# Moving the setup of the constant hidden row, the bias rows and tau to later trips of the pipelined loop

A Trainium2 kernel in raw Bass for eight cores, reviewed for correctness before it was run.

## The reference

~~~python
import numpy as np
import jax
import jax.numpy as jnp
def _softmax(x, axis=-1):
    return jax.nn.softmax(x, axis=axis)
def _gelu(x):
    return jax.nn.gelu(x, approximate=True)
def _silu(x):
    return jax.nn.silu(x)
def _sigmoid(x):
    return jax.nn.sigmoid(x)
def _layernorm(x, axis=-1, eps=1e-5):
    m = jnp.mean(x, axis=axis, keepdims=True)
    v = jnp.var(x, axis=axis, keepdims=True)
    return (x - m) / jnp.sqrt(v + eps)
def _scatter_add(tgt, idx, src, axis=0):
    return tgt.at[idx].add(src)
def _segment_sum(src, seg, n):
    return jax.ops.segment_sum(src, seg, n)
kernel_name = 'mk_sandwich_d1_jaxref_1024_8fa582'
def setup_inputs(seed: int = 0):
    np.random.seed(seed)
    _w = jnp.asarray
    def _L0_attn_setup():
        import jax, jax.numpy as jnp
        import numpy as np
        B, T, C = (4, 4096, 1024)
        key = jax.random.key(seed)
        x = jax.random.normal(key, (B, T, C), dtype=jnp.float32)
        return {'x': x}
    _L0_attn_in = _L0_attn_setup()
    def _L0_ffn_setup():
        import jax, jax.numpy as jnp
        import numpy as np
        B, T, D = (8, 4096, 1024)
        NUM_SLOTS = 64
        TOP_K = 8
        DQ = D // 4
        DH = D // 2
        def _forward(x, slot_init, w1, b1, w2, b2, tau, Wih, Whh, bih, bhh, wq, bq, wk, bk, wv, bv, ln_g, ln_b, wvp, bvp, wo, bo):
            Bx, Tx, Dx = x.shape
            S = jnp.broadcast_to(slot_init[None], (Bx, NUM_SLOTS, Dx)).astype(x.dtype)
            slot_mean = jnp.broadcast_to(S.mean(axis=1, keepdims=True), (Bx, Tx, Dx))
            ctx = jnp.concatenate([x, slot_mean], axis=-1)
            h = jax.nn.gelu(ctx @ w1 + b1, approximate=False)
            route_logits = (h @ w2 + b2) / (jnp.abs(tau) + 0.1)
            topk_vals, topk_idx = jax.lax.top_k(route_logits, TOP_K)
            topk_w = jax.nn.softmax(topk_vals, axis=-1)
            alpha = (jax.nn.one_hot(topk_idx, NUM_SLOTS, dtype=x.dtype) * topk_w[..., None]).sum(axis=-2)
            slot_input = jnp.einsum('bts,btd->bsd', alpha, x)
            denom = alpha.sum(axis=1) + 1e-08
            si = slot_input / denom[..., None]
            gi = si @ Wih.T + bih
            gh = S @ Whh.T + bhh
            i_r, i_z, i_n = jnp.split(gi, 3, axis=-1)
            h_r, h_z, h_n = jnp.split(gh, 3, axis=-1)
            r = jax.nn.sigmoid(i_r + h_r)
            z = jax.nn.sigmoid(i_z + h_z)
            n = jnp.tanh(i_n + r * h_n)
            S_new = (1.0 - z) * n + z * S
            q = S_new @ wq + bq
            k = S_new @ wk + bk
            v = S_new @ wv + bv
            scale = DQ ** (-0.5)
            attn = jax.nn.softmax(jnp.einsum('bsq,btq->bst', q, k) * scale, axis=-1)
            S_comm = jnp.einsum('bst,btd->bsd', attn, v)
            y = S_new + S_comm
            mu = y.mean(axis=-1, keepdims=True)
            var = y.var(axis=-1, keepdims=True)
            y = (y - mu) * jax.lax.rsqrt(var + 1e-05) * ln_g + ln_b
            slot_values = y @ wvp + bvp
            out = jnp.einsum('bts,bsd->btd', alpha, slot_values)
            return out @ wo + bo
        key = jax.random.key(seed)
        ks = jax.random.split(key, 24)
        n = lambda k, shp, s=0.02: jax.random.normal(k, shp, dtype=jnp.float32) * s
        return {'x': jax.random.normal(ks[0], (B, T, D), dtype=jnp.float32), 'slot_init': n(ks[1], (NUM_SLOTS, D)), 'w1': n(ks[2], (2 * D, DH)), 'b1': jnp.zeros((DH,)), 'w2': n(ks[3], (DH, NUM_SLOTS)), 'b2': jnp.zeros((NUM_SLOTS,)), 'tau': jnp.ones((1,)), 'Wih': n(ks[4], (3 * D, D)), 'Whh': n(ks[5], (3 * D, D)), 'bih': jnp.zeros((3 * D,)), 'bhh': jnp.zeros((3 * D,)), 'wq': n(ks[6], (D, DQ)), 'bq': jnp.zeros((DQ,)), 'wk': n(ks[7], (D, DQ)), 'bk': jnp.zeros((DQ,)), 'wv': n(ks[8], (D, D)), 'bv': jnp.zeros((D,)), 'ln_g': jnp.ones((D,)), 'ln_b': jnp.zeros((D,)), 'wvp': n(ks[9], (D, D)), 'bvp': jnp.zeros((D,)), 'wo': n(ks[10], (D, D)), 'bo': jnp.zeros((D,))}
    _L0_ffn_in = _L0_ffn_setup()
    _d = {
        "L0_attn_x": _L0_attn_in["x"],
        "L0_ffn_slot_init": _L0_ffn_in["slot_init"],
        "L0_ffn_w1": _L0_ffn_in["w1"],
        "L0_ffn_b1": _L0_ffn_in["b1"],
        "L0_ffn_w2": _L0_ffn_in["w2"],
        "L0_ffn_b2": _L0_ffn_in["b2"],
        "L0_ffn_tau": _L0_ffn_in["tau"],
        "L0_ffn_Wih": _L0_ffn_in["Wih"],
        "L0_ffn_Whh": _L0_ffn_in["Whh"],
        "L0_ffn_bih": _L0_ffn_in["bih"],
        "L0_ffn_bhh": _L0_ffn_in["bhh"],
        "L0_ffn_wq": _L0_ffn_in["wq"],
        "L0_ffn_bq": _L0_ffn_in["bq"],
        "L0_ffn_wk": _L0_ffn_in["wk"],
        "L0_ffn_bk": _L0_ffn_in["bk"],
        "L0_ffn_wv": _L0_ffn_in["wv"],
        "L0_ffn_bv": _L0_ffn_in["bv"],
        "L0_ffn_ln_g": _L0_ffn_in["ln_g"],
        "L0_ffn_ln_b": _L0_ffn_in["ln_b"],
        "L0_ffn_wvp": _L0_ffn_in["wvp"],
        "L0_ffn_bvp": _L0_ffn_in["bvp"],
        "L0_ffn_wo": _L0_ffn_in["wo"],
        "L0_ffn_bo": _L0_ffn_in["bo"],
    }
    _x0 = _d["L0_attn_x"]
    _d["L0_attn_x"] = jax.random.normal(jax.random.fold_in(jax.random.key(seed), 1), (8, 4096, 1024), dtype=_x0.dtype)
    del _x0
    return _d
def reference(L0_attn_x, L0_ffn_slot_init, L0_ffn_w1, L0_ffn_b1, L0_ffn_w2, L0_ffn_b2, L0_ffn_tau, L0_ffn_Wih, L0_ffn_Whh, L0_ffn_bih, L0_ffn_bhh, L0_ffn_wq, L0_ffn_bq, L0_ffn_wk, L0_ffn_bk, L0_ffn_wv, L0_ffn_bv, L0_ffn_ln_g, L0_ffn_ln_b, L0_ffn_wvp, L0_ffn_bvp, L0_ffn_wo, L0_ffn_bo):
    def _L0_attn_ref(x):
        import jax, jax.numpy as jnp
        import numpy as np
        B, T, C = (4, 4096, 1024)
        t = x.shape[1]
        tril = jnp.tril(jnp.ones((t, t), dtype=x.dtype))
        wei = jnp.where(tril == 0, -jnp.inf, jnp.zeros((t, t), dtype=x.dtype))
        wei = jax.nn.softmax(wei, axis=-1)
        out = jnp.einsum('ts,bsc->btc', wei, x)
        return out
    def _L0_ffn_ref(x, slot_init, w1, b1, w2, b2, tau, Wih, Whh, bih, bhh, wq, bq, wk, bk, wv, bv, ln_g, ln_b, wvp, bvp, wo, bo):
        import jax, jax.numpy as jnp
        import numpy as np
        B, T, D = (8, 4096, 1024)
        NUM_SLOTS = 64
        TOP_K = 8
        DQ = D // 4
        DH = D // 2
        def _forward(x, slot_init, w1, b1, w2, b2, tau, Wih, Whh, bih, bhh, wq, bq, wk, bk, wv, bv, ln_g, ln_b, wvp, bvp, wo, bo):
            Bx, Tx, Dx = x.shape
            S = jnp.broadcast_to(slot_init[None], (Bx, NUM_SLOTS, Dx)).astype(x.dtype)
            slot_mean = jnp.broadcast_to(S.mean(axis=1, keepdims=True), (Bx, Tx, Dx))
            ctx = jnp.concatenate([x, slot_mean], axis=-1)
            h = jax.nn.gelu(ctx @ w1 + b1, approximate=False)
            route_logits = (h @ w2 + b2) / (jnp.abs(tau) + 0.1)
            topk_vals, topk_idx = jax.lax.top_k(route_logits, TOP_K)
            topk_w = jax.nn.softmax(topk_vals, axis=-1)
            alpha = (jax.nn.one_hot(topk_idx, NUM_SLOTS, dtype=x.dtype) * topk_w[..., None]).sum(axis=-2)
            slot_input = jnp.einsum('bts,btd->bsd', alpha, x)
            denom = alpha.sum(axis=1) + 1e-08
            si = slot_input / denom[..., None]
            gi = si @ Wih.T + bih
            gh = S @ Whh.T + bhh
            i_r, i_z, i_n = jnp.split(gi, 3, axis=-1)
            h_r, h_z, h_n = jnp.split(gh, 3, axis=-1)
            r = jax.nn.sigmoid(i_r + h_r)
            z = jax.nn.sigmoid(i_z + h_z)
            n = jnp.tanh(i_n + r * h_n)
            S_new = (1.0 - z) * n + z * S
            q = S_new @ wq + bq
            k = S_new @ wk + bk
            v = S_new @ wv + bv
            scale = DQ ** (-0.5)
            attn = jax.nn.softmax(jnp.einsum('bsq,btq->bst', q, k) * scale, axis=-1)
            S_comm = jnp.einsum('bst,btd->bsd', attn, v)
            y = S_new + S_comm
            mu = y.mean(axis=-1, keepdims=True)
            var = y.var(axis=-1, keepdims=True)
            y = (y - mu) * jax.lax.rsqrt(var + 1e-05) * ln_g + ln_b
            slot_values = y @ wvp + bvp
            out = jnp.einsum('bts,bsd->btd', alpha, slot_values)
            return out @ wo + bo
        return _forward(x, slot_init, w1, b1, w2, b2, tau, Wih, Whh, bih, bhh, wq, bq, wk, bk, wv, bv, ln_g, ln_b, wvp, bvp, wo, bo)
    x = L0_attn_x
    x = x + _layernorm(_L0_attn_ref(_layernorm(x, axis=-1)), axis=-1)
    x = x + _layernorm(_L0_ffn_ref(_layernorm(x, axis=-1), L0_ffn_slot_init, L0_ffn_w1, L0_ffn_b1, L0_ffn_w2, L0_ffn_b2, L0_ffn_tau, L0_ffn_Wih, L0_ffn_Whh, L0_ffn_bih, L0_ffn_bhh, L0_ffn_wq, L0_ffn_bq, L0_ffn_wk, L0_ffn_bk, L0_ffn_wv, L0_ffn_bv, L0_ffn_ln_g, L0_ffn_ln_b, L0_ffn_wvp, L0_ffn_bvp, L0_ffn_wo, L0_ffn_bo), axis=-1)
    return x
~~~

## The kernel before

This version passed the check below.

~~~python
import numpy as np
import ml_dtypes
import concourse.bass as bass
import concourse.mybir as mybir
from concourse.bass_utils import run_bass_kernel_spmd
from contextlib import ExitStack
F32 = mybir.dt.float32
BF16 = mybir.dt.bfloat16
AF = mybir.ActivationFunctionType
OP = mybir.AluOpType
AX = mybir.AxisListType.X
P = 128
NT = 32
NP = NT // 2
D = 1024
H = 512
NS = 64
DQ = 256
EPS = 1e-5
NCORES = 8
NX1 = 5
NX3 = 8
GC = 4
NW = 2
NMID = 4
NSL = NW + NMID
NCHUNK = 52
NG = NCHUNK // GC
ROWS = ("bhr", "bhz", "bhn", "bir", "biz", "bin", "bv", "bvp", "g", "b", "bo")
NROW = 2 * len(ROWS)
SELECT = {"r": ("bhr", "bir"), "z": ("bhz", "biz"), "hn": ("bhn",), "in": ("bin",), "bv": ("bv",),
          "bvp": ("bvp",), "g": ("g",), "b": ("b",), "bo0": 0, "bo1": 1}
NSEL = len(SELECT)
BY_TILE = ("stats", "make_x1", "cumsum", "sq_c", "scale2", "make_x2", "sq_x", "make_x3", "trans",
           "evac_t", "slot_in")
ORDER = [
    ("hidden_b", -2), ("top", -3), ("sq_x", -1), ("stats", 6), ("sq_c", 1), ("shift", -3),
    ("make_x2", 0), ("trans", -2), ("hidden_a", -2), ("exps", -3), ("weigh", -3), ("scale2", 1),
    ("sq_x", 0), ("cumsum", 2), ("make_x3", -1), ("slot_in", -8), ("slot_in", -7), ("make_x1", 3),
    ("make_x2", 1), ("gelu_b", -2), ("evac_t", -2), ("make_x3", 0), ("gelu_a", -2), ("stats", 7),
    ("sq_c", 2), ("scale2", 2), ("trans", -1), ("logits", -2), ("cumsum", 3), ("evac_t", -1),
    ("make_x1", 4),
]
class Lane:
    def __init__(self, sem):
        self.sem = sem
        self.count = 0
        self.ops = []
        self.reached = {}
    def _need(self, need):
        out = []
        for tok in need:
            if tok is None:
                continue
            sem, val = tok
            if self.reached.get(id(sem), 0) < val:
                self.reached[id(sem)] = val
                out.append(tok)
        return out
    def put(self, fn, *need):
        w = self._need(need)
        self.count += 1
        self.ops.append((w, fn, self.sem, 1))
        return (self.sem, self.count)
    def quiet(self, fn, *need):
        self.ops.append((self._need(need), fn, None, 0))
    def dma(self, sem, fn, *need):
        self.ops.append((self._need(need), fn, sem, 16))
        return (sem, 16)
    def wait(self, *need):
        self.ops.append((self._need(need), None, None, 0))
    def play(self, eng):
        for waits, fn, sem, inc in self.ops:
            for s, v in waits:
                eng.wait_ge(s, v)
            if fn is None:
                continue
            ins = fn(eng)
            if sem is not None:
                ins.then_inc(sem, inc)
def _build():
    nc = bass.Bass("TRN2", target_bir_lowering=False)
    def din(name, shp, dt=F32):
        return nc.dram_tensor(name, shp, dt, kind="ExternalInput").ap()
    x_d = din("x", [NT * P, D])
    out_d = nc.dram_tensor("out", [NT * P, D], F32, kind="ExternalOutput").ap()
    w1a_d = din("w1a", [P, 8 * H])
    w1b_d = din("w1b", [P, 8 * H])
    w2_d = din("w2", [P, 4 * NS])
    b1_d = din("b1", [H])
    b2_d = din("b2", [NS])
    tau_d = din("tau", [1])
    st_d = din("slotT", [P, 8 * NS])
    spk_d = din("slotP", [P, H])
    whh_d = din("whh", [3, P, 8 * D])
    wmid_d = din("wmid", [NG, P, GC * D])
    rows_d = din("rows", [NROW, H])
    bqk_d = din("bqk", [P, 4])
    wbf_d = nc.dram_tensor("wbf", [NG, P, GC * D], BF16, kind="Internal").ap()
    cmat_d = din("c_mat", [P, 4 * P], BF16)
    ce2_d = din("c_e2", [P, NT])
    cps_d = din("c_ps", [P, P])
    csel_d = din("c_sel", [NS, NSEL * P], BF16)
    x_r = x_d.rearrange("(j p) c -> p j c", p=P)
    out_r = out_d.rearrange("(j p) c -> p j c", p=P)
    def row(ap, n, parts):
        return ap.rearrange("(o j) -> o j", o=1).broadcast_to((parts, n))
    es = ExitStack()
    with es:
        sbt = lambda name, shp, dt=F32: es.enter_context(nc.sbuf_tensor(name, shp, dt))
        nsem = [0]
        def sem(name):
            nsem[0] += 1
            return es.enter_context(nc.semaphore(f"{name}_{nsem[0]}"))
        PE, DV, AC, PO = (Lane(sem(n)) for n in ("pe", "dv", "ac", "po"))
        SP = Lane(None)
        sb_x = sbt("sb_x", [P, NT * D])
        cmat = sbt("cmat", [P, 4 * P], BF16)
        c_e2 = sbt("ce2", [P, NT])
        alpha = sbt("alpha", [P, NT * NS], BF16)
        gh = sbt("gh", [P, 3 * H])
        sT = sbt("sT", [P, 8 * NS], BF16)
        w2 = sbt("w2_s", [P, 4 * NS], BF16)
        b2b = sbt("b2b", [P, NS])
        mv = sbt("mv", [P, NT * 2])
        nm = sbt("nm", [P, NT])
        r1 = sbt("r1", [P, NT])
        sq = sbt("sqs", [P, NT])
        s2 = sq
        vr = sbt("vr", [P, NT])
        r3 = vr
        half = sbt("half", [P, 4])
        tmp = sbt("tmp", [P, 8])
        smT = sbt("smT", [P, 8], BF16)
        smf = sbt("smf", [P, 8])
        crow = sbt("crow", [P, H], BF16)
        brow = sbt("brow", [NS, H], BF16)
        csel = sbt("csel", [NS, NSEL * P], BF16)
        tau = sbt("tau_s", [P, 1])
        itau = sbt("itau", [P, 1])
        bn6 = sbt("bn6", [P, 24])
        wsl = sbt("wsl", [P, NW * GC * D], BF16)
        tri, upr, one, eye = (cmat[:, k * P:(k + 1) * P] for k in range(4))
        R0 = es.enter_context(nc.psum_tensor("R0", [P, D], F32))
        R1 = es.enter_context(nc.psum_tensor("R1", [P, D], F32))
        R2 = es.enter_context(nc.psum_tensor("R2", [P, D], F32))
        R3 = es.enter_context(nc.psum_tensor("R3", [P, D], F32))
        RR = [R0, R1, R2, R3]
        SI = R2[:, 0:H]
        XB = R2[:, H:D].bitcast(BF16)
        BA = R3[:, 0:H]
        BB = R3[:, H:D]
        ea = ExitStack()
        sba = lambda name, shp, dt=F32: ea.enter_context(nc.sbuf_tensor(name, shp, dt))
        x1b = sba("x1b", [P, NX1 * D], BF16)
        w1a = sba("w1a_s", [P, 8 * H], BF16)
        junk = sba("junk", [P, D], BF16)
        xT = sba("xT", [P, 8 * 2 * P], BF16)
        htb = sba("htb", [P, 4 * 2 * P], BF16)
        x3b = sba("x3b_s", [P, NX3 * D], BF16)
        Lb = sba("Lb", [P, 2 * 4 * NS])
        db = sba("db", [P, 4 * NS])
        eb = db
        m8 = sba("m8", [P, 2 * 32])
        zb = sba("zb", [P, 4])
        rz = sba("rz", [P, 4])
        w1b = x3b[:, 4 * D:4 * D + 8 * H]
        rowf = x3b[0:NS, 3 * D:4 * D].bitcast(F32)
        b1r = Lb[0:NS, 0:H]
        xtail = sb_x[:, 24 * D:32 * D].bitcast(BF16)
        whh_at = (xtail[:, 0:8 * D], xtail[:, 8 * D:16 * D], wsl[:])
        def xs(j):
            return sb_x[:, j * D:(j + 1) * D]
        def x1s(j):
            return x1b[:, (j % NX1) * D:(j % NX1 + 1) * D]
        def x3s(j):
            return x3b[:, (j % NX3) * D:(j % NX3 + 1) * D]
        xTv = xT[:].rearrange("p (c t k) -> p c t k", t=2, k=P)
        kc = SP.dma(sem("c"), lambda s: s.dma_start(out=cmat[:], in_=cmat_d))
        xin = {}
        def load_x(a, n, *need):
            k = SP.dma(sem("x"), lambda s: s.dma_start(
                out=sb_x[:, a * D:(a + n) * D].rearrange("p (j c) -> p j c", c=D),
                in_=x_r[:, a:a + n, :]), *need)
            for j in range(a, a + n):
                xin[j] = k
        def gdma(name, out, in_, *need):
            return PO.dma(sem(name), lambda g: g.dma_start(out=out, in_=in_), *need)
        kst = gdma("st", sT[:], st_d)
        krz0 = PO.put(lambda g: g.memset(rowf, 0.0))
        khalf = PO.put(lambda g: g.memset(half[:], -0.5))
        kcz = PO.put(lambda g: g.memset(crow[:], 0.0))
        kbz = PO.put(lambda g: g.memset(brow[:], 0.0))
        load_x(0, 2)
        ke2 = SP.dma(sem("e2"), lambda s: s.dma_start(out=c_e2[:], in_=ce2_d))
        ktau = SP.dma(sem("tau"), lambda s: s.dma_start(out=tau[:], in_=row(tau_d, 1, P)))
        kb1 = SP.dma(sem("b1"), lambda s: s.dma_start(out=b1r, in_=row(b1_d, H, NS)))
        kb2 = SP.dma(sem("b2"), lambda s: s.dma_start(out=b2b[:], in_=row(b2_d, NS, P)))
        load_x(2, 2)
        krow = [SP.dma(sem("rows"), lambda s, o=o: s.dma_start(out=rowf[o:o + NROW, :], in_=rows_d), krz0)
                for o in (0, 32)]
        ksel = SP.dma(sem("sel"), lambda s: s.dma_start(out=csel[:], in_=csel_d))
        for a in range(4, 24, 2):
            load_x(a, 2)
        kw1a = gdma("w1a", w1a[:], w1a_d, xin[0])
        kw1b = gdma("w1b", w1b, w1b_d)
        kw2 = gdma("w2", w2[:], w2_d)
        kwh = {}
        t = DV.put(lambda v: v.tensor_reduce(smf[:], sT[:].rearrange("p (c s) -> p c s", s=NS),
                                             axis=AX, op=OP.add), kst)
        ksm = DV.put(lambda v: v.tensor_scalar(smT[:], smf[:], 1.0 / NS, None, op0=OP.mult), t)
        kst1, kr1, kx1, kC, kq, ks2, kx2, kv, kr3, kx3 = ({} for _ in range(10))
        kT, kxT, khA, khB, kgA, kgB, kL, kLe, kmx, kd, ke, kal, ksi, kag = ({} for _ in range(14))
        tt = {}
        def stats(j):
            b = bn6[:, (j % 2) * 12:(j % 2) * 12 + 12]
            DV.put(lambda v: v.bn_stats(b[:, 0:6], sb_x[:, j * D:j * D + H]), xin[j])
            t = DV.put(lambda v: v.bn_stats(b[:, 6:12], sb_x[:, j * D + H:(j + 1) * D]))
            kag[j] = DV.put(lambda v: v.bn_aggr(mv[:, 2 * j:2 * j + 2], b), t)
            n = 2 if j in (1, 3) else 4 if j > 3 and j % 4 == 3 else 0
            if not n:
                return
            a = j - n + 1
            mvp = mv[:, 2 * a:2 * j + 2].rearrange("p (t k) -> p t k", k=2)
            kn = DV.put(lambda v: v.tensor_scalar(nm[:, a:j + 1], mvp[:, :, 0], -1.0, None, op0=OP.mult), kag[j])
            t = PO.put(lambda g: g.tensor_scalar(r1[:, a:j + 1], mvp[:, :, 1], EPS, 1.0,
                                                 op0=OP.add, op1=OP.mult), kag[j])
            kr = PO.put(lambda g: g.tensor_tensor(r1[:, a:j + 1], r1[:, a:j + 1], half[:, 0:n],
                                                  op=OP.pow), t, khalf)
            for q in range(a, j + 1):
                kst1[q], kr1[q] = kn, kr
        def make_x1(j):
            kx1[j] = PO.put(lambda g: g.tensor_scalar(x1s(j), xs(j), nm[:, j:j + 1], r1[:, j:j + 1],
                                                      op0=OP.add, op1=OP.mult),
                            kr1[j], kst1[j], kC.get(j - NX1 + 2))
        def cumsum(j):
            R = RR[j % 2]
            first = j < 2
            if j >= 2:
                for h in range(2):
                    PE.quiet(lambda e, h=h: e.matmul(R[:, h * H:(h + 1) * H], upr, x1s(j - 2)[:, h * H:(h + 1) * H],
                                                     start=False, stop=False, skip_group_check=True),
                             kx1[j - 2], kx2[j - 2], kq[j - 2])
            if j >= 1:
                for h in range(2):
                    PE.quiet(lambda e, h=h: e.matmul(R[:, h * H:(h + 1) * H], one, x1s(j - 1)[:, h * H:(h + 1) * H],
                                                     start=(j == 1), stop=False, skip_group_check=True),
                             kx1[j - 1], kc)
            PE.quiet(lambda e: e.matmul(R[:, 0:H], tri, x1s(j)[:, 0:H], start=(j == 0), stop=True,
                                        skip_group_check=True), kx1[j], kc)
            kC[j] = PE.put(lambda e: e.matmul(R[:, H:D], tri, x1s(j)[:, H:D], start=(j == 0), stop=True,
                                              skip_group_check=True))
        def sq_c(j):
            kq[j] = AC.put(lambda a: a.activation(junk[:], RR[j % 2][:], AF.Square, scale=1.0 / 32.0,
                                                  accum_out=sq[:, j:j + 1]), kC[j], tt.get("junk"))
            tt["junk"] = kq[j]
        def scale2(j):
            t = PO.put(lambda g: g.tensor_tensor(s2[:, j:j + 1], sq[:, j:j + 1], c_e2[:, j:j + 1], op=OP.add),
                       kq[j], ke2)
            ks2[j] = PO.put(lambda g: g.tensor_tensor(s2[:, j:j + 1], s2[:, j:j + 1], half[:, 0:1], op=OP.pow), t)
        def make_x2(j):
            kx2[j] = DV.put(lambda v: v.scalar_tensor_tensor(xs(j), RR[j % 2][:], s2[:, j:j + 1], xs(j),
                                                             op0=OP.mult, op1=OP.add), ks2[j], kx1[j])
        def sq_x(j):
            kv[j] = AC.put(lambda a: a.activation(junk[:], xs(j), AF.Square, bias=nm[:, j:j + 1],
                                                  accum_out=vr[:, j:j + 1]), kx2[j], tt.get("junk"))
            tt["junk"] = kv[j]
        def make_x3(j):
            t = PO.put(lambda g: g.tensor_scalar(r3[:, j:j + 1], vr[:, j:j + 1], 1.0 / D, EPS,
                                                 op0=OP.mult, op1=OP.add), kv[j])
            t = PO.put(lambda g: g.tensor_tensor(r3[:, j:j + 1], r3[:, j:j + 1], half[:, 0:1], op=OP.pow), t)
            kx3[j] = PO.put(lambda g: g.tensor_scalar(x3s(j), xs(j), nm[:, j:j + 1], r3[:, j:j + 1],
                                                      op0=OP.add, op1=OP.mult),
                            t, kx2[j], ksi.get(j - NX3), kT.get(j - NX3))
        def trans(j):
            for dc in range(8):
                fn = lambda e, dc=dc: e.transpose(XB[:, dc * P:(dc + 1) * P],
                                                  x3s(j)[:, dc * P:(dc + 1) * P], eye)
                if dc < 7:
                    PE.quiet(fn, kx3[j], kxT.get(j - 1))
                else:
                    kT[j] = PE.put(fn)
        def evac_t(j):
            kxT[j] = DV.put(lambda v: v.tensor_copy(xTv[:, :, j % 2, :],
                                                    XB.rearrange("p (c k) -> p c k", k=P)),
                            kT[j], khA.get(j // 2 - 1), khB.get(j // 2 - 1))
        def hidden(i, bank, jcs, out, *need):
            for q, jc in enumerate(jcs):
                ob = bank[:, q * 2 * P:(q + 1) * 2 * P]
                for dc in range(8):
                    PE.quiet(lambda e, jc=jc, dc=dc, ob=ob, q=q: e.matmul(
                        ob, w1a[:, dc * H + jc * P:dc * H + (jc + 1) * P],
                        xT[:, dc * 2 * P:(dc + 1) * 2 * P], start=(q == 0 and dc == 0), stop=False,
                        skip_group_check=True), kxT[2 * i], kxT[2 * i + 1], kw1a, *need)
                out[i] = PE.put(lambda e, jc=jc, ob=ob: e.matmul(
                    ob, crow[:, jc * P:(jc + 1) * P], one.unsqueeze(1).broadcast_to((P, 2, P)),
                    start=False, stop=True, skip_group_check=True), *kcr)
        def hidden_a(i):
            hidden(i, BA, (0, 1), khA, kLe.get(i - 1))
        def hidden_b(i):
            hidden(i, BB, (2, 3), khB, kgB.get(i - 1), tt.get("ghB"))
        def gelu_a(i):
            kgA[i] = AC.put(lambda a: a.activation(htb[:, 0:H], BA, AF.Gelu), khA[i], kL.get(i - 1))
        def gelu_b(i):
            kgB[i] = AC.put(lambda a: a.activation(htb[:, H:D], BB, AF.Gelu), khB[i], kL.get(i - 1))
        def logits(i):
            for t2 in range(2):
                for jc in range(4):
                    fn = lambda e, t2=t2, jc=jc: e.matmul(
                        BA[:, t2 * NS:(t2 + 1) * NS], htb[:, jc * 2 * P + t2 * P:jc * 2 * P + (t2 + 1) * P],
                        w2[:, jc * NS:(jc + 1) * NS], start=(t2 == 0 and jc == 0), stop=(jc == 3),
                        skip_group_check=True)
                    if t2 == 1 and jc == 3:
                        kL[i] = PE.put(fn)
                    else:
                        PE.quiet(fn, kgA[i], kgB[i], kw2)
        def Lg(k):
            return Lb[:, (k % 2) * 4 * NS:(k % 2 + 1) * 4 * NS]
        def m8g(k, r):
            v = m8[:, (k % 2) * 32:(k % 2 + 1) * 32].rearrange("p (t k) -> p t k", k=8)
            return v[:, :, r:r + 1].broadcast_to((P, 4, NS))
        def by4(ap):
            return ap.rearrange("p (t s) -> p t s", s=NS)
        def top(i):
            k, o = i // 2, (i % 2) * 2 * NS
            lo = Lg(k)[:, o:o + 2 * NS]
            kLe[i] = DV.put(lambda v: v.tensor_tensor(
                lo.rearrange("p (t s) -> p t s", s=NS), BA[:, 0:2 * NS].rearrange("p (t s) -> p t s", s=NS),
                b2b[:].unsqueeze(1).broadcast_to((P, 2, NS)), op=OP.add), kL[i], kb2, kal.get(4 * k - 5))
            for t2 in range(2):
                q = (k % 2) * 32 + (i % 2) * 16 + 8 * t2
                kmx[i] = DV.put(lambda v, t2=t2, q=q: v.max(out=m8[:, q:q + 8], in_=lo[:, t2 * NS:(t2 + 1) * NS]),
                                kLe[i])
        def shift(i):
            if i % 2:
                k = i // 2
                kd[k] = DV.put(lambda v: v.tensor_tensor(by4(db[:]), by4(Lg(k)), m8g(k, 0), op=OP.subtract),
                               kmx[i], ke.get(k - 1))
        def exps(i):
            if i % 2:
                k = i // 2
                AC.quiet(lambda a: a.preload_act_table(AF.Exp))
                ke[k] = AC.put(lambda a: a.activation(eb[:], db[:], AF.Exp, scale=itau[:]), kd[k], kit,
                               kal.get(4 * k - 1))
                if k < NT // 4 - 1:
                    AC.quiet(lambda a: a.preload_act_table(AF.Gelu))
        def weigh(i):
            if i % 2:
                k = i // 2
                m = DV.put(lambda v: v.tensor_tensor(by4(Lg(k)), by4(Lg(k)), m8g(k, 7), op=OP.is_ge), kd[k])
                t = DV.put(lambda v: v.tensor_tensor(eb[:], eb[:], Lg(k), op=OP.mult), ke[k], m)
                t = DV.put(lambda v: v.tensor_reduce(zb[:], by4(eb[:]), axis=AX, op=OP.add), t)
                t = DV.put(lambda v: v.reciprocal(rz[:], zb[:]), t)
                t = DV.put(lambda v: v.tensor_tensor(
                    by4(alpha[:, 4 * k * NS:4 * (k + 1) * NS]), by4(eb[:]),
                    rz[:].unsqueeze(2).broadcast_to((P, 4, NS)), op=OP.mult), t)
                for q in range(4 * k, 4 * k + 4):
                    kal[q] = t
        def slot_in(j):
            for dc in range(8):
                fn = lambda e, dc=dc: e.matmul(SI[:, dc * NS:(dc + 1) * NS], x3s(j)[:, dc * P:(dc + 1) * P],
                                               alpha[:, j * NS:(j + 1) * NS], start=(j == 0 and dc == 0),
                                               stop=(j == NT - 1), skip_group_check=True)
                if dc < 7:
                    PE.quiet(fn, kal[j], kx3[j])
                else:
                    ksi[j] = PE.put(fn)
        kgh = {}
        def add_rows(out, what, first=True, *need):
            k = list(SELECT).index(what)
            return PE.put(lambda e: e.matmul(out, csel[:, k * P:(k + 1) * P], brow[:], start=first, stop=False,
                                             skip_group_check=True), ksel, *kbr, *need)
        def gate_h(g, bank, *need):
            add_rows(bank, ("r", "z", "hn")[g], True, *need)
            for dc in range(8):
                for h in range(2):
                    fn = lambda e, dc=dc, h=h: e.matmul(
                        bank[h * NS:(h + 1) * NS, :], sT[:, dc * NS:(dc + 1) * NS],
                        whh_at[g][:, dc * D + h * H:dc * D + (h + 1) * H], start=False, stop=(dc == 7),
                        skip_group_check=True)
                    if dc == 7 and h == 1:
                        t = PE.put(fn)
                    else:
                        PE.quiet(fn, kwh[g], kst, *need)
            kgh[g] = AC.put(lambda a: a.activation(gh[:, g * H:(g + 1) * H], bank, AF.Identity), t)
            return t
        for dc in range(8):
            fn = lambda e, dc=dc: e.matmul(
                BB[0:NS, :], smT[:, dc:dc + 1].broadcast_to((P, NS)), w1b[:, dc * H:(dc + 1) * H],
                start=(dc == 0), stop=(dc == 7))
            if dc == 7:
                kc0 = PE.put(fn)
            else:
                PE.quiet(fn, kw1b, ksm)
        def const_row():
            t = DV.put(lambda v: v.tensor_tensor(b1r, BB[0:NS, :], b1r, op=OP.add), kc0, kb1)
            a = DV.put(lambda v: v.tensor_copy(crow[0:1, :], b1r[0:1, :]), t, kcz)
            h = DV.put(lambda v: v.tensor_copy(htb[32:33, 0:H], b1r[32:33, :]), t)
            b = DV.put(lambda v: v.tensor_tensor(crow[32:33, :], b1r[32:33, :], htb[32:33, 0:H], op=OP.subtract),
                       h, kcz)
            return a, b
        def bias_rows():
            a = DV.put(lambda v: v.tensor_copy(brow[0:32, :], rowf[0:32, :]), kbz, *krow)
            h = DV.put(lambda v: v.tensor_copy(htb[32:64, H:D], rowf[32:64, :]), *krow)
            b = DV.put(lambda v: v.tensor_tensor(brow[32:64, :], rowf[32:64, :], htb[32:64, H:D], op=OP.subtract),
                       h, kbz)
            return a, b
        def tau_row():
            t = DV.put(lambda v: v.tensor_reduce(tmp[:, 0:1], tau[:], axis=AX, op=OP.max,
                                                 apply_absolute_value=True), ktau)
            t = DV.put(lambda v: v.tensor_scalar(tmp[:, 1:2], tmp[:, 0:1], 0.1, None, op0=OP.add), t)
            return DV.put(lambda v: v.reciprocal(itau[:], tmp[:, 1:2]), t)
        AC.quiet(lambda a: a.preload_act_table(AF.Gelu))
        STAGE = dict(stats=stats, make_x1=make_x1, cumsum=cumsum, sq_c=sq_c, scale2=scale2, make_x2=make_x2,
                     sq_x=sq_x, make_x3=make_x3, trans=trans, evac_t=evac_t, slot_in=slot_in, hidden_a=hidden_a,
                     hidden_b=hidden_b, gelu_a=gelu_a, gelu_b=gelu_b, logits=logits, top=top, shift=shift,
                     exps=exps, weigh=weigh)
        WHH_AT = {1: 0, 3: 1, 5: 2}
        GATE_AT = {5: 0, 8: 1, 11: 2}
        CAST_AT = {8: (2,), 9: (3,), 10: (4,), 11: (5,), 12: (7, 9), 13: (11,), 14: (6,)}
        def slot(g):
            w = g % NSL
            return (wsl[:, w * GC * D:(w + 1) * GC * D] if w < NW else
                    msl[:, (w - NW) * GC * D:(w - NW + 1) * GC * D])
        DN = R1[:, 0:NS]
        def weight_sum(tiles):
            for j in tiles:
                t = PE.put(lambda e, j=j: e.matmul(DN, one, alpha[:, j * NS:(j + 1) * NS], start=(j == 0),
                                                   stop=(j == NT - 1), skip_group_check=True), kal[j], kx2[NT - 1])
            return t
        tw = {}
        kcast = {}
        for i in range(-4, NP + 6):
            if i in GATE_AT:
                g = GATE_AT[i]
                t = gate_h(g, BB, kgB[i - 3])
                tt["ghB"] = kgh[g]
                if g < 2:
                    load_x(24 + 4 * g, 2, t)
                    load_x(26 + 4 * g, 2, t)
                else:
                    tt["slots"] = t
            if i == 0:
                kcr = const_row()
                kit = tau_row()
                kbr = bias_rows()
            if i in WHH_AT:
                g = WHH_AT[i]
                kwh[g] = gdma("whh", whh_at[g], whh_d[g], *((kc0,) if g == 2 else ()))
            if i in CAST_AT:
                for g in CAST_AT[i]:
                    kcast[g] = gdma("cast", wbf_d[g], wmid_d[g])
            if i == 12:
                for g in range(NW):
                    tw[g] = gdma("wm", slot(g), wmid_d[g], tt["slots"])
            if i == NP + 2:
                weight_sum(range(0, NT - 4))
            if i == NP + 3:
                kdn = weight_sum(range(NT - 4, NT))
            for name, off in ORDER:
                n = 2 * i + off if name in BY_TILE else i + off
                if 0 <= n < (NT if name in BY_TILE else NP):
                    STAGE[name](n)
        ea.close()
        em = ExitStack()
        sbm = lambda name, shp, dt=F32: em.enter_context(nc.sbuf_tensor(name, shp, dt))
        msl = sbm("msl", [P, NMID * GC * D], BF16)
        spk = sbm("spk", [P, H])
        c_ps = sbm("cps", [P, P])
        aT = sbm("aT", [P, NP * P], BF16)
        siT = sbm("siT", [P, H], BF16)
        svd = sbm("svd", [P, D], BF16)
        snb = svd[:, 0:H]
        snT = svd[:, H:D]
        vb = siT
        svT = sbm("svT", [P, 8 * 2 * NS], BF16)
        svf = wsl[:, 4 * D:6 * D].bitcast(F32)
        dnr = sbm("dnr", [P, NS])
        qd = sbm("qd", [P, 2 * P], BF16)
        kTs = sbm("kTs", [P, 2 * NS], BF16)
        bqk = sbm("bqk_s", [P, 4])
        ebd = sbm("ebd", [P, P], BF16)
        ebT = sbm("ebT", [P, P], BF16)
        sm = sbm("smx", [P, 16])
        st3 = sbm("st3", [P, 4])
        last_c = kC[NT - 1]
        last_h = khA[NP - 1]
        last_l = kL[NP - 1]
        last_si = ksi[NT - 1]
        last_al = kal[NT - 1]
        last_sqx = kv[NT - 1]
        after_ab = (last_h, last_l, last_si, last_al, last_c, last_sqx)
        kuse = {}
        def wch(c):
            return slot(c // GC)[:, (c % GC) * D:(c % GC + 1) * D]
        def fetch(g):
            free = ((kuse[GC * (g - NSL) + GC - 1],) if g >= NSL else (last_c,) if g == NW else
                    (last_c, last_h) if g == NW + 1 else (last_h, last_l, last_sqx) if g == NW + 2 else after_ab)
            if g in kcast:
                tw[g] = SP.dma(sem("w"), lambda e: e.dma_start(out=slot(g), in_=wbf_d[g]), kcast[g], *free)
            else:
                tw[g] = gdma("w", slot(g), wmid_d[g], *free)
        for g in range(NW, NSL):
            fetch(g)
        stream = iter(range(NSL, NG))
        def feed(n):
            for _ in range(n):
                g = next(stream, None)
                if g is not None:
                    fetch(g)
        kspk = SP.dma(sem("spk"), lambda e: e.dma_start(out=spk[:], in_=spk_d), *after_ab)
        kps = SP.dma(sem("ps"), lambda e: e.dma_start(out=c_ps[:], in_=cps_d), *after_ab)
        kbqk = SP.dma(sem("bqk"), lambda e: e.dma_start(out=bqk[:], in_=bqk_d), *after_ab)
        t = DV.put(lambda v: v.tensor_scalar(dnr[:], DN, 1e-8, None, op0=OP.add), kdn, *after_ab)
        t = DV.put(lambda v: v.reciprocal(dnr[:], dnr[:]), t)
        ksiT = DV.put(lambda v: v.tensor_tensor(
            siT[:].rearrange("p (c s) -> p c s", s=NS), SI.rearrange("p (c s) -> p c s", s=NS),
            dnr[:].unsqueeze(1).broadcast_to((P, 8, NS)), op=OP.mult), t, last_si)
        AC.quiet(lambda a: a.preload_act_table(AF.Exp), last_al)
        kebd = DV.put(lambda v: v.memset(ebd[:], 0.0))
        def proj(bank, lhs, c0, klhs, rows, *need):
            if rows:
                add_rows(bank, rows, True, *need)
            for dc in range(8):
                for h in range(2):
                    fn = lambda e, dc=dc, h=h: e.matmul(
                        bank[h * NS:(h + 1) * NS, :], lhs[:, dc * NS:(dc + 1) * NS],
                        wch(c0 + dc)[:, h * H:(h + 1) * H], start=(dc == 0 and not rows), stop=(dc == 7),
                        skip_group_check=True)
                    if h == 1:
                        kuse[c0 + dc] = PE.put(fn)
                    else:
                        PE.quiet(fn, tw[(c0 + dc) // GC], klhs, *need)
            return kuse[c0 + 7]
        G_R, G_Z, G_N = BA, BB, R0[:, 0:H]
        kr = proj(G_R, siT, 0, ksiT, None, kLe[NP - 1])
        feed(2)
        pr = gh[:, 0:H]
        pz = gh[:, H:D]
        hn = gh[:, D:D + H]
        t = DV.put(lambda v: v.tensor_tensor(pr, G_R, pr, op=OP.add), kr, kgh[0])
        t = AC.put(lambda a: a.activation(pr, pr, AF.Tanh, scale=0.5), t)
        khn = DV.put(lambda v: v.scalar_tensor_tensor(hn, pr, 1.0, hn, op0=OP.add, op1=OP.mult), t, kgh[2])
        kz = proj(G_Z, siT, 8, ksiT, None, kgB[NP - 1])
        feed(2)
        t = DV.put(lambda v: v.tensor_tensor(pz, G_Z, pz, op=OP.add), kz, kgh[1])
        kzt = AC.put(lambda a: a.activation(pz, pz, AF.Tanh, scale=0.5), t)
        kzs = DV.put(lambda v: v.scalar_tensor_tensor(spk[:], pz, 1.0, spk[:], op0=OP.add, op1=OP.mult), kzt, kspk)
        komz = DV.put(lambda v: v.tensor_scalar(pz, pz, -0.5, 0.5, op0=OP.mult, op1=OP.add), kzs)
        kaT = {}
        def alpha_t(q):
            PT = R0[:, H:D].bitcast(BF16)
            for k in range(4):
                fn = lambda e, k=k: e.transpose(PT[:, k * P:(k + 1) * P],
                                                alpha[:, (4 * q + k) * P:(4 * q + k + 1) * P], eye)
                if k < 3:
                    PE.quiet(fn, kal[8 * q + 7], kx2[NT - 2], kaT.get(q - 1))
                else:
                    t = PE.put(fn)
            kaT[q] = AC.put(lambda a: a.activation(aT[:, 4 * q * P:4 * (q + 1) * P], PT[:, 0:4 * P], AF.Identity),
                            t, *after_ab)
        for q in range(4):
            alpha_t(q)
        kn = proj(G_N, siT, 16, ksiT, "in", kx2[NT - 2])
        feed(2)
        t = DV.put(lambda v: v.scalar_tensor_tensor(hn, hn, 0.5, G_N, op0=OP.mult, op1=OP.add), kn, khn)
        kgn = t
        t = AC.put(lambda a: a.activation(hn, hn, AF.Tanh), t)
        t = DV.put(lambda v: v.tensor_tensor(hn, hn, pz, op=OP.mult), t, komz)
        ksn = DV.put(lambda v: v.scalar_tensor_tensor(snb, spk[:], 0.5, hn, op0=OP.mult, op1=OP.add), t, kzs, *after_ab)
        ksnf = DV.put(lambda v: v.scalar_tensor_tensor(hn, spk[:], 0.5, hn, op0=OP.mult, op1=OP.add), ksn)
        def turn(dst, src, ksrc, dup=1):
            for k in range(4):
                fn = lambda e, k=k: e.transpose(XB[:, k * P:(k + 1) * P], src[:, k * P:(k + 1) * P], eye)
                if k < 3:
                    PE.quiet(fn, ksrc, *tt["xb"])
                else:
                    t = PE.put(fn)
            xv = XB[:, 0:4 * P].rearrange("p (k h s) -> p k h s", h=2, s=NS)
            view = lambda u: dst.rearrange("p (h k u s) -> p k h u s", h=2, k=4, u=dup)[:, :, :, u, :]
            tt["xb"] = [DV.put(lambda v: v.tensor_copy(view(0), xv), t)]
            if dup == 2:
                tt["xb"].append(AC.put(lambda a: a.activation(view(1), xv, AF.Identity), t, tt["xb"][0]))
            return tt["xb"]
        tt["xb"] = [kxT[NT - 1]]
        ksnT = turn(snT, snb, ksn)
        QK = R0[:, 0:H]
        for m in range(4):
            for dc in range(8):
                c = 24 + dc // 2
                o = (dc % 2) * H + m * P
                fn = lambda e, m=m, dc=dc, c=c, o=o: e.matmul(
                    QK[:, m * NS:(m + 1) * NS], wch(c)[:, o:o + P], snT[:, dc * NS:(dc + 1) * NS],
                    start=(m == 0 and dc == 0), stop=(dc == 7), skip_group_check=True)
                if m == 3 and dc % 2 == 1:
                    kuse[c] = PE.put(fn)
                else:
                    PE.quiet(fn, tw[c // GC], *ksnT, kgn)
        kqk = kuse[27]
        feed(1)
        for kc2 in range(2):
            tq = DV.put(lambda v, k=kc2: v.tensor_scalar(
                qd[:, k * P:(k + 1) * P].rearrange("p (u s) -> p u s", s=NS),
                QK[:, k * NS:(k + 1) * NS].unsqueeze(1).broadcast_to((P, 2, NS)), bqk[:, k:k + 1], 1.0 / 16.0,
                op0=OP.add, op1=OP.mult), kqk, kbqk)
            tk = DV.put(lambda v, k=kc2: v.tensor_scalar(
                kTs[:, k * NS:(k + 1) * NS], QK[:, (2 + k) * NS:(3 + k) * NS], bqk[:, 2 + k:3 + k], None,
                op0=OP.add), kqk, kbqk)
        SC = R1[:, H:H + NS]
        for k in range(2):
            fn = lambda e, k=k: e.matmul(SC, qd[:, k * P:(k + 1) * P], kTs[:, k * NS:(k + 1) * NS],
                                         start=(k == 0), stop=(k == 1))
            if k == 0:
                PE.quiet(fn, tq, tk, kx2[NT - 1])
            else:
                t = PE.put(fn)
        t = DV.put(lambda v: v.tensor_reduce(sm[:, 0:1], SC, axis=AX, op=OP.max), t)
        t = DV.put(lambda v: v.tensor_scalar(sm[:, 1:2], sm[:, 0:1], -1.0, None, op0=OP.mult), t)
        for h in range(2):
            te = AC.put(lambda a, h=h: a.activation(
                ebd[h * NS:(h + 1) * NS, h * NS:(h + 1) * NS], SC[h * NS:(h + 1) * NS, :], AF.Exp,
                bias=sm[h * NS:(h + 1) * NS, 1:2], accum_out=sm[h * NS:(h + 1) * NS, 2:3]), t, kebd)
        krz = DV.put(lambda v: v.reciprocal(sm[:, 3:4], sm[:, 2:3]), te)
        t = PE.put(lambda e: e.transpose(XB[:, 0:P], ebd[:], eye), te, *tt["xb"])
        kebT = DV.put(lambda v: v.tensor_copy(ebT[:], XB[:, 0:P]), t)
        tt["xb"] = [kebT]
        kvp = proj(BA, snT, 28, ksnT[0], "bv", kr, khn)
        feed(2)
        kvb = AC.put(lambda a: a.activation(vb[:], BA, AF.Identity), kvp, kn)
        kav = PE.put(lambda e: e.matmul(BB, ebT[:], vb[:], start=True, stop=True), kebT, kvb, kzt)
        GB, BB2 = SI, R1[:, 0:H]
        kgg = add_rows(GB, "g", True, ksiT)
        kgg = add_rows(BB2, "b", True, ksiT)
        yv = pr
        t = DV.put(lambda v: v.scalar_tensor_tensor(yv, BB, sm[:, 3:4], hn, op0=OP.mult, op1=OP.add), kav, krz, ksnf)
        t = DV.put(lambda v: v.bn_stats(bn6[:, 0:6], yv), t)
        t = DV.put(lambda v: v.bn_aggr(st3[:, 0:2], bn6[:, 0:6]), t)
        t = DV.put(lambda v: v.tensor_tensor(st3[:, 2:3], st3[:, 0:1], st3[:, 0:1], op=OP.mult), t)
        PSM = R1[:, H:H + 3]
        t = PE.put(lambda e: e.matmul(PSM, c_ps[:], st3[:, 0:3], start=True, stop=True), t, kps)
        t = DV.put(lambda v: v.tensor_copy(sm[:, 4:7], PSM), t)
        ta = DV.put(lambda v: v.tensor_scalar(sm[:, 7:8], sm[:, 4:5], -1.0, None, op0=OP.mult), t)
        tb_ = DV.put(lambda v: v.scalar_tensor_tensor(sm[:, 8:9], sm[:, 4:5], sm[:, 7:8], sm[:, 6:7],
                                                      op0=OP.mult, op1=OP.add), ta)
        t = DV.put(lambda v: v.scalar_tensor_tensor(sm[:, 9:10], sm[:, 5:6], EPS, sm[:, 8:9],
                                                    op0=OP.add, op1=OP.add), tb_)
        kyr = PO.put(lambda g: g.tensor_tensor(sm[:, 10:11], sm[:, 9:10], half[:, 0:1], op=OP.pow), t)
        t = DV.put(lambda v: v.scalar_tensor_tensor(yv, yv, sm[:, 7:8], GB, op0=OP.add, op1=OP.mult), ta, kgg)
        kyn = DV.put(lambda v: v.scalar_tensor_tensor(snb, yv, sm[:, 10:11], BB2, op0=OP.mult, op1=OP.add),
                     t, kyr, kgg)
        kynT = turn(siT[:], snb, kyn)
        ksv = proj(BA, siT, 36, kynT[0], "bvp", kvb)
        feed(1)
        ksvb = AC.put(lambda a: a.activation(vb[:], BA, AF.Identity), ksv)
        ksvT = turn(svT[:], vb, ksvb, dup=2)
        S2 = R0
        for h in range(2):
            add_rows(S2[:, h * H:(h + 1) * H], f"bo{h}", True, tk, kaT[3])
        for dc in range(8):
            for h in range(2):
                fn = lambda e, dc=dc, h=h: e.matmul(
                    S2[:, h * H:(h + 1) * H], svT[:, dc * P:(dc + 1) * P], wch(44 + dc)[:, h * H:(h + 1) * H],
                    start=False, stop=(dc == 7), skip_group_check=True)
                if dc == 7 and h == 1:
                    ks2v = PE.put(fn)
                else:
                    PE.quiet(fn, tw[(44 + dc) // GC], *ksvT)
        t = AC.put(lambda a: a.activation(svf, S2[:], AF.Identity, accum_out=sm[:, 11:12]), ks2v, *after_ab)
        t = DV.put(lambda v: v.tensor_scalar(sm[:, 12:13], sm[:, 11:12], -1.0 / D, None, op0=OP.mult), t)
        ksvd = DV.put(lambda v: v.tensor_scalar(svd[:], svf, sm[:, 12:13], None, op0=OP.add), t)
        kP, kf = {}, {}
        sout = []
        for j in range(NT + 1):
            if j < NT:
                R = RR[j % 4]
                r = (j % 2) * NS
                for h in range(2):
                    fn = lambda e, h=h, R=R, r=r, j=j: e.matmul(
                        R[:, h * H:(h + 1) * H], aT[r:r + NS, (j // 2) * P:(j // 2 + 1) * P],
                        svd[r:r + NS, h * H:(h + 1) * H], start=True, stop=True)
                    if h == 0:
                        PE.quiet(fn, ksvd, kaT[j // 8], kf.get(j - 4))
                    else:
                        kP[j] = PE.put(fn)
                junk2 = svT
                t = AC.put(lambda a, R=R, j=j: a.activation(junk2[:], R[:], AF.Square, scale=1.0 / 32.0,
                                                            accum_out=sq[:, j:j + 1]),
                           kP[j], tt["junk"] if j else ks2v)
                tt["junk"] = t
                t = PO.put(lambda g, j=j: g.tensor_scalar(s2[:, j:j + 1], sq[:, j:j + 1], EPS, 1.0,
                                                          op0=OP.add, op1=OP.mult), t)
                ks2[j] = PO.put(lambda g, j=j: g.tensor_tensor(s2[:, j:j + 1], s2[:, j:j + 1], half[:, 0:1],
                                                               op=OP.pow), t)
                kf[j] = DV.put(lambda v, R=R, j=j: v.scalar_tensor_tensor(
                    xs(j), R[:], s2[:, j:j + 1], xs(j), op0=OP.mult, op1=OP.add), ks2[j])
                sout.append(SP.dma(sem("out"), lambda s, j=j: s.dma_start(out=out_r[:, j, :], in_=xs(j)), kf[j]))
        SP.wait(*sout)
        em.close()
        blk = es.enter_context(nc.Block())
        @blk.sync
        def _(s):
            SP.play(s)
        @blk.gpsimd
        def _(g):
            PO.play(g)
        @blk.vector
        def _(v):
            DV.play(v)
        @blk.scalar
        def _(a):
            AC.play(a)
        @blk.tensor
        def _(e):
            PE.play(e)
    return nc
def _consts():
    tri = np.triu(np.ones((P, P)))
    cm = np.concatenate([tri, np.ones((P, P)) - tri, np.ones((P, P)), np.eye(P)], axis=1)
    t = np.arange(NT * P, dtype=np.float64).reshape(NT, P).T
    e2 = (EPS * (t + 1.0) ** 2).astype(np.float32)
    k = np.arange(P) % NS
    ps = (0.5 * (k[:, None] == k[None, :])).astype(np.float32)
    sel = np.zeros((NS, NSEL, P))
    for k, what in enumerate(SELECT.values()):
        for base in (0, 32):
            if isinstance(what, int):
                sel[base + 2 * ROWS.index("bo") + what, k, :] = 1.0
                continue
            for name in what:
                for h in range(2):
                    sel[base + 2 * ROWS.index(name) + h, k, h * NS:(h + 1) * NS] = 1.0
    sel = sel.reshape(NS, NSEL * P).astype(ml_dtypes.bfloat16)
    return cm.astype(ml_dtypes.bfloat16), np.ascontiguousarray(e2), ps, sel
def _chunks(w):
    return np.ascontiguousarray(w.reshape(8, P, w.shape[1]))
def kernel(**inputs):
    nc = _build()
    f = {k.replace("L0_ffn_", ""): np.ascontiguousarray(np.asarray(v, dtype=np.float32))
         for k, v in inputs.items()}
    x = f["L0_attn_x"]
    cm, e2, ps, sel = _consts()
    pm = lambda w: np.ascontiguousarray(w.reshape(-1, P, w.shape[1]).transpose(1, 0, 2).reshape(P, -1))
    wihT = f["Wih"].T
    whhT = f["Whh"].T
    wqk = np.concatenate([f["wq"], f["wk"]], axis=1)
    wmid = np.concatenate(
        [_chunks(np.ascontiguousarray(wihT[:, g * D:(g + 1) * D])) for g in range(3)]
        + [wqk.reshape(4, 2, P, H).transpose(0, 2, 1, 3).reshape(4, P, D)]
        + [_chunks(f[k]) for k in ("wv", "wvp", "wo")], axis=0)
    shared = {
        "w1a": pm(f["w1"][:D]), "w1b": pm(f["w1"][D:]), "w2": pm(f["w2"]),
        "b1": f["b1"], "b2": f["b2"], "tau": f["tau"],
        "slotT": pm(np.ascontiguousarray(f["slot_init"].T)),
        "slotP": np.concatenate([f["slot_init"][:, :H], f["slot_init"][:, H:]], axis=0),
        "whh": np.stack([pm(np.ascontiguousarray(whhT[:, g * D:(g + 1) * D])) for g in range(3)]),
        "wmid": np.ascontiguousarray(wmid.reshape(NG, GC, P, D).transpose(0, 2, 1, 3)).reshape(NG, P, GC * D),
        "rows": np.concatenate([f["bhh"], f["bih"]] + [f[k] for k in ("bv", "bvp", "ln_g", "ln_b", "bo")])
        .reshape(NROW, H),
        "bqk": np.ascontiguousarray(np.concatenate([f["bq"].reshape(2, P), f["bk"].reshape(2, P)]).T),
        "c_mat": cm, "c_e2": e2, "c_ps": ps, "c_sel": sel,
    }
    in_maps = [dict(shared, x=np.ascontiguousarray(x[c])) for c in range(NCORES)]
    res = run_bass_kernel_spmd(nc, in_maps, core_ids=list(range(NCORES)))
    return np.stack([r["out"] for r in res.results], axis=0)
~~~

## The change

The slot-mean half of the first FFN layer is one constant row, made by eight matmuls over `w1b` and some small vector ops. The change issues these matmuls and `const_row` at trip 2, just before the first `hidden_b`, and `bias_rows` and `tau_row` at trip 1. The in-order engines can then start the layer-norm and cumulative-sum pipeline without waiting for the large weight loads. Because `w1b` and `rowf` borrow slots 4–7 and slot 3 of `x3b`, `make_x3` gains waits on `kc0` and `kbr` before it first overwrites those slots.

~~~diff
--- before.py
+++ after.py
@@ -270,9 +270,10 @@
                                                  op0=OP.mult, op1=OP.add), kv[j])
             t = PO.put(lambda g: g.tensor_tensor(r3[:, j:j + 1], r3[:, j:j + 1], half[:, 0:1], op=OP.pow), t)
             kx3[j] = PO.put(lambda g: g.tensor_scalar(x3s(j), xs(j), nm[:, j:j + 1], r3[:, j:j + 1],
                                                       op0=OP.add, op1=OP.mult),
-                            t, kx2[j], ksi.get(j - NX3), kT.get(j - NX3))
+                            t, kx2[j], ksi.get(j - NX3), kT.get(j - NX3), kc0 if 4 <= j < NX3 else None,
+                            *(kbr if j == 3 else ()))
         def trans(j):
             for dc in range(8):
                 fn = lambda e, dc=dc: e.transpose(XB[:, dc * P:(dc + 1) * P],
                                                   x3s(j)[:, dc * P:(dc + 1) * P], eye)
@@ -383,16 +384,16 @@
                     else:
                         PE.quiet(fn, kwh[g], kst, *need)
             kgh[g] = AC.put(lambda a: a.activation(gh[:, g * H:(g + 1) * H], bank, AF.Identity), t)
             return t
-        for dc in range(8):
-            fn = lambda e, dc=dc: e.matmul(
-                BB[0:NS, :], smT[:, dc:dc + 1].broadcast_to((P, NS)), w1b[:, dc * H:(dc + 1) * H],
-                start=(dc == 0), stop=(dc == 7))
-            if dc == 7:
-                kc0 = PE.put(fn)
-            else:
-                PE.quiet(fn, kw1b, ksm)
+        def const_sum():
+            for dc in range(8):
+                fn = lambda e, dc=dc: e.matmul(
+                    BB[0:NS, :], smT[:, dc:dc + 1].broadcast_to((P, NS)), w1b[:, dc * H:(dc + 1) * H],
+                    start=(dc == 0), stop=(dc == 7))
+                if dc < 7:
+                    PE.quiet(fn, kw1b, ksm)
+            return PE.put(fn)
         def const_row():
             t = DV.put(lambda v: v.tensor_tensor(b1r, BB[0:NS, :], b1r, op=OP.add), kc0, kb1)
             a = DV.put(lambda v: v.tensor_copy(crow[0:1, :], b1r[0:1, :]), t, kcz)
             h = DV.put(lambda v: v.tensor_copy(htb[32:33, 0:H], b1r[32:33, :]), t)
@@ -439,12 +440,14 @@
                     load_x(24 + 4 * g, 2, t)
                     load_x(26 + 4 * g, 2, t)
                 else:
                     tt["slots"] = t
-            if i == 0:
+            if i == 1:
+                kbr = bias_rows()
+                kit = tau_row()
+            if i == 2:
+                kc0 = const_sum()
                 kcr = const_row()
-                kit = tau_row()
-                kbr = bias_rows()
             if i in WHH_AT:
                 g = WHH_AT[i]
                 kwh[g] = gdma("whh", whh_at[g], whh_d[g], *((kc0,) if g == 2 else ()))
             if i in CAST_AT:
~~~

## The check

The check is the build for the chip, then a run in the instruction-level simulator with its race detector on. The run must end, and the outputs must be finite and agree with the reference within bounds. The ways it can end:

A. it passes
B. a data race: two accesses to the same memory (SBUF, PSUM or DRAM) that nothing orders, a PSUM bank conflict among them
C. a semaphore race: a wait that different increments can meet, or an increment or clear that is not ordered with a wait and can change what the wait sees
D. deadlock or hang: instructions wait on each other for ever, whether the build finds the cycle, the simulator stops, or the run times out
E. NaN or inf turns up in an output or on the way
F. wrong values: finite, but they differ from the reference by more than the check allows
G. a read of memory that was never written or still holds another tile's data, or an access out of bounds
H. the build refuses the kernel: no space, an operand or instruction that the hardware rules do not allow, or a check of the builder such as low-precision accumulation
I. the chip stops the program with an error

## The review, before the run

**PSUM bank BB (`R3[:, H:D]`), the place of least trust.** `const_sum` writes `BB[0:NS, :]` on the tensor engine. `const_row` reads it on the vector engine with `b1r, BB[0:NS, :], b1r, op=OP.add`, after `kc0`. The next writer is `hidden_b(0)`.

- `("hidden_b", -2)` is first in `ORDER`, so `hidden_b(0)` is issued at i = 2. On the PE it directly follows `const_sum`.
- Its first eight matmuls are `quiet`. They wait on `kxT[0]`, `kxT[1]`, `kw1a`, `kgB.get(-1)` and `tt.get("ghB")`; the last two are None at this trip.
- Only the closing matmul of each column group takes `*kcr`. By then the eight matmuls have already written columns 0–255 of BB on all 128 partitions, the first with `start=True`.

The question is whether `kxT[1]` covers the read. `evac_t` has offsets -2 and -1 by tile, so `evac_t(0)` and `evac_t(1)` are issued at i = 1. `const_row` is now issued at i = 2, so its vector-semaphore values are larger than `kxT[1]`. Waiting for `kxT[1]` therefore says nothing about the read.

In the old order `const_row` was issued at i = 0, ahead of both `evac_t` calls. The in-order vector queue and the `kxT` waits then protected the bank without an explicit token. The move removes that accidental order and puts nothing in its place.

When `const_sum` completes, the vector add is released and the PE may go straight on to `hidden_b(0)`. If `kw1a` and `kxT[1]` are already met, which is likely, the two overlap in one bank and in quadrants 0 and 1. The Trainium skill's "PSUM — Partial Sum Buffer" says a TensorE write and a VectorE read in the same bank and quadrant at once is a collision with wrong data. Even without overlap in time, no semaphore path leads from the read to the write, so a race detector should report it. Passing `*kcr` to the first matmuls of `hidden_b(0)` would close it.

**`w1b` in x3b slots 4–7.** `make_x3(4)` to `make_x3(7)` now wait on `kc0`, the last reader. `make_x3(4)` runs at i = 2, after `kc0` is bound. Safe.

**`rowf` in slot 3.** `make_x3(3)` runs at i = 2 and waits on both `kbr` tokens; `bias_rows` is issued at i = 1. Safe.

**`htb` as scratch.** `gelu_a(0)` and `gelu_b(0)` wait on `khA[0]` and `khB[0]`. Those matmuls wait on `kcr`, which comes after `bias_rows` in the vector queue. Safe.

**`b1r` in `Lb`.** The first overwrite is `top(0)` at i = 3, behind `kL[0]`, the gelus and `kcr`. Safe.

**Names bound in time.** `kcr` is first used at i = 2. `kit` is first used by `exps(1)` at i = 4, and `kbr` by `make_x3(3)` at i = 2. The `kc0` wait of the third `whh` load is at i = 5. The conditional expressions in `make_x3` do not touch unbound names for small j. Safe.

**Deadlock.** Before `const_sum` the PE holds only `cumsum` up to tile 5 and `trans(0)`, `trans(1)`. None of them needs `kcr` or a later `make_x3`. The `w1b`, `b1`, `tau` and row loads are queued before the loop. No cycle.

**Semaphore counts.** Every `put` still adds one in queue order, and DMA semaphores are one per transfer. No changed wait can be met by another increment.

**Numerics and shapes.** The matmul operands, the `start`/`stop` flags and the split into high and low rows are unchanged. If the PE wins the race, `crow` picks up hidden pre-activations instead of the constant row: finite but wrong, and seen after the race itself.

Chances: A 3%, B 90%, C 1%, D 2%, E 1%, F 2%, G 1%, H 0%, I 0%.

Forecast: B.

## The result

The version failed with a data race.

~~~text
PsumBankConflict: PSUM bank conflict (core 0): DVE READ(R3) and the earlier PE WRITE(R3) both use PSUM bank 7, partitions 0-31, and nothing orders them: the earlier instruction is PE instruction #62 and engine DVE is only synchronized with PE instructions through #54. Two engines may not access one 2048-byte PSUM bank within the same 32-partition quadrant at the same time, reads included and whether or not their bytes overlap (here partitions 0-127 on PE and 0-63 on DVE): the bank is one single-ported RAM per partition and the hardware does not arbitrate. On trn2 the NEFF runs to completion and NRT reports TRAINIUM_NC_ERROR_TYPE_PSUM_COLLISION (NRT_EXEC_COMPLETED_WITH_ERR, code 1004), a colliding read can return corrupted data and a colliding Activation or DVE write is mostly dropped; measured for every pairing of a PE write, an Activation read or write and a DVE read or write in one block, clean across quadrants and across banks. Order the two with a semaphore wait, or put them on different banks. (neuron-cc's scheduler fences such pairs, in a pass concourse does not run; Tile serializes the accesses to each PSUM bank.)
Prior Instruction I-1946 :  PE Matmult out=[dt.float32@R3_set+512:[[1024, 128], [1, 256]]] in=[dt.bfloat16@xT_set+1792:[[2048, 128], [1, 256]], dt.bfloat16@w1a_s_set+3840:[[4096, 128], [1, 128]]] start_tensor_calc=False stop_tensor_calc=False tile_size=(128, 128) tile_position=(0, 0) 
Current Instruction I-881 : DVE TensorTensor out=[dt.float32@Lb_set:[[512, 64], [1, 512]]] in=[dt.float32@R3_set+512:[[1024, 64], [1, 512]], dt.float32@Lb_set:[[512, 64], [1, 512]]] op=AluOpType.add  update:S[dv_2]++1
~~~

## The repair

A later version passed the same check. Against the failing version:

~~~diff
--- before.py
+++ after.py
@@ -388,13 +388,13 @@
         def const_sum():
             for dc in range(8):
                 fn = lambda e, dc=dc: e.matmul(
-                    BB[0:NS, :], smT[:, dc:dc + 1].broadcast_to((P, NS)), w1b[:, dc * H:(dc + 1) * H],
+                    SI[0:NS, :], smT[:, dc:dc + 1].broadcast_to((P, NS)), w1b[:, dc * H:(dc + 1) * H],
                     start=(dc == 0), stop=(dc == 7))
                 if dc < 7:
                     PE.quiet(fn, kw1b, ksm)
             return PE.put(fn)
         def const_row():
-            t = DV.put(lambda v: v.tensor_tensor(b1r, BB[0:NS, :], b1r, op=OP.add), kc0, kb1)
+            t = DV.put(lambda v: v.tensor_tensor(b1r, SI[0:NS, :], b1r, op=OP.add), kc0, kb1)
             a = DV.put(lambda v: v.tensor_copy(crow[0:1, :], b1r[0:1, :]), t, kcz)
             h = DV.put(lambda v: v.tensor_copy(htb[32:33, 0:H], b1r[32:33, :]), t)
             b = DV.put(lambda v: v.tensor_tensor(crow[32:33, :], b1r[32:33, :], htb[32:33, 0:H], op=OP.subtract),
~~~

## Which parts matter

Each of these was run through the same check:

- only the part of the repair at lines 391 to 391 (from `BB[0:NS, :], smT[:, dc:dc + 1].broadcast_to((P, NS)), w1b[:, dc * H:(d`) of the failing version: read memory that it had not written, or went out of bounds ("RuntimeError: Attempt to read data for psum tensor R3 (id: 4) accessed memory that's partially uninitialized")
- only the part of the repair at lines 397 to 397 (from `t = DV.put(lambda v: v.tensor_tensor(b1r, BB[0:NS, :], b1r, op=OP.add)`) of the failing version: read memory that it had not written, or went out of bounds ("RuntimeError: Attempt to read data for psum tensor R2 (id: 3) accessed memory that's uninitialized")

## Why

**The fault.** `const_sum` writes the bank BB (`R3[:, H:D]`) and `const_row` reads it back on the vector engine: `v.tensor_tensor(b1r, BB[0:NS, :], b1r, op=OP.add), kc0, kb1`. The change moved both to trip 2, where the next PE work is `hidden_b(0)`, the first entry of `ORDER`, and it writes the same bank.

The eight `quiet` matmuls that open `hidden_b(0)` wait on `kxT[0]`, `kxT[1]` and `kw1a`. `kgB.get(-1)` and `tt.get("ghB")` are None. Only the closing matmul of each column group takes `*kcr`, the tokens that follow the read.

**Why the waits do not cover the read.** `evac_t(0)` and `evac_t(1)` are put on the vector lane in trip 1, and `const_row` in trip 2. A wait for `kxT[1]` is therefore met before the read has run. In the passing version `const_row` was put at trip 0, ahead of both evacuations, so the same wait implied that the read was over. That implicit order went with the move.

**The numbers in the message.** The PE instructions up to the end of `const_sum` can be counted:

- `cumsum(0)` has 2, `cumsum(1)` has 4 and `cumsum(2)` to `cumsum(5)` have 6 each: 30.
- `trans(0)` and `trans(1)` have 8 each: 46.
- `const_sum` has 8: 54.

So #54 is the matmul behind `kc0`, the last PE instruction the vector engine has synchronized with. #62 is the eighth matmul of `hidden_b(0)`. Its operands agree: `xT` offset 1792 is `dc` = 7, and `w1a` offset 3840 is 7·512 + 2·128, so `jc` = 2. The ninth matmul waits on `kcr`, so #62 is the furthest the PE can get before the read. The output, 256 columns at `R3` offset 512, lies in bank 7, where the DVE add reads 64 partitions.

**The repair.** Both changed lines move the temporary sum from BB to `SI`, which is `R2[:, 0:H]`, another bank. The opening matmuls of `hidden_b(0)` may then run ahead of `const_row`, because they no longer touch what `const_row` reads.

The next writer of `SI` is `slot_in(0)`, put in trip 4. It waits on `kal[0]`, a vector token from `weigh(1)` in trip 4, later in the lane than the read in trip 2. Its first matmul has `start=True`, so the old sum is not accumulated. `XB` is the other half of `R2`, a separate bank. The hazard is removed, not hidden from the checker.

**The parts.** Neither line works alone. With only the write moved, the add reads BB without the sum: "partially uninitialized" fits `hidden_b(0)` having filled columns 0–255 only, which is an inference. With only the read moved, it reads `SI` before anything has written it. The two lines are one relocation.

**What has no part in it.** The new waits in `make_x3` and the move of `bias_rows` and `tau_row` to trip 1 stay unchanged in the version that passed. `const_sum` and `const_row` also stay at trip 2: that place was harmful only together with the shared bank.

**Not settled.** The message says the two accesses are unordered and names the PE write as earlier; it does not say whether they overlapped in time. Giving `*kcr` to the opening matmuls of `hidden_b(0)` should also order them, at the price of a PE stall; not run.

## On a chip

Yes: by the Trainium skill's "PSUM — Partial Sum Buffer", a TensorE write and a VectorE read in one bank and quadrant at once raise `PSUM_COLLISION` (status 1004), and the read can return wrong data. By the code, even without overlap in time, matmuls that land before the read replace columns 0–255 of the sum, so `crow` would be wrong there. Whether the two overlap on a given run is not shown.

## The review in hindsight

The forecast was right, and for the right reason. The deciding step was to ask what `kxT[1]` implies after the move: "`const_row` is now issued at i = 2, so its vector-semaphore values are larger than `kxT[1]`." Together with "Only the closing matmul of each column group takes `*kcr`", that left eight matmuls free to write BB, and the tool names the eighth. The review also saw that the older order was accidental, which explains why the same waits had been enough before.

One imprecision: "`crow` picks up hidden pre-activations instead of the constant row" holds for columns 0–255 only. Columns 256–511 wait behind the `*kcr` matmul and keep the sum, as the review's own column count implies.

Its suggested repair differs from the one that was run: it adds a wait where the repair moves the buffer. It was not run.

## What to carry to other kernels

When work is moved later on an in-order engine, list every wait elsewhere that covered it only because it came earlier in that queue: a token from an instruction ahead of the moved read says nothing about the read. For a borrowed PSUM bank, check the first writer after the read, and check its first instruction, not just the last one that carries the explicit token. If a temporary is moved to another bank instead, check that the bank's earlier accesses are ordered before the write, that its next writer waits on something ordered after the read, and that this writer does not accumulate onto the temporary; the write and the read must move together.
